# Cross-attention kernel: last key chunk computed with the value projection, and prompt logits taken from the score matmul

A Trainium2 kernel in Tile, reviewed for correctness before it was run.

## The reference

~~~python
import numpy as np
import jax
import jax.numpy as jnp
def _softmax(x, axis=-1):
    return jax.nn.softmax(x, axis=axis)
def _gelu(x):
    return jax.nn.gelu(x, approximate=True)
def _silu(x):
    return jax.nn.silu(x)
def _sigmoid(x):
    return jax.nn.sigmoid(x)
def _layernorm(x, axis=-1, eps=1e-05):
    m = jnp.mean(x, axis=axis, keepdims=True)
    v = jnp.var(x, axis=axis, keepdims=True)
    return (x - m) / jnp.sqrt(v + eps)
def _scatter_add(tgt, idx, src, axis=0):
    return tgt.at[idx].add(src)
def _segment_sum(src, seg, n):
    return jax.ops.segment_sum(src, seg, n)
kernel_name = 'mk_xattn_seq_d1_seqx_r4_088bf2'
def setup_inputs(seed: int=0):
    np.random.seed(seed)
    _w = jnp.asarray
    def _rec_inputs():
        import jax
        import jax.numpy as jnp
        _rk = jax.random.key(seed)
        x = -0.000719 + 1.001 * jax.random.normal(jax.random.fold_in(_rk, 1), (8, 112, 320), jnp.float32)
        _lenS = 112 - jax.random.randint(jax.random.fold_in(_rk, 7), (8,), 0, max(1, 112 // 4) + 1, jnp.int32)
        _lenS2 = 375 - jax.random.randint(jax.random.fold_in(_rk, 8), (8,), 0, max(1, 375 // 4) + 1, jnp.int32)
        _ctx_2048P = jax.random.normal(jax.random.fold_in(_rk, 11), (8, 16, 512), jnp.float32)
        _ctx_2048c = jax.random.dirichlet(jax.random.fold_in(_rk, 511), 0.3 * jnp.ones((16,), jnp.float32), (8, 375))
        _ctx_2048t = jnp.einsum('bsk,bkd->bsd', _ctx_2048c, _ctx_2048P)
        _ctx_2048t = _ctx_2048t * jax.lax.rsqrt(jnp.mean(jnp.square(_ctx_2048t)) + 1e-12) * 0.953939
        ctx_2048 = 0.00257118 + 0.99863 * (_ctx_2048t + 0.3 * jax.random.normal(jax.random.fold_in(_rk, 611), (8, 375, 512), jnp.float32))
        fside_S_0 = jax.random.uniform(jax.random.fold_in(_rk, 12), (112,), jnp.float32, 0.0, 0.999706)
        return (x, ctx_2048, fside_S_0)
    x, ctx_2048, fside_S_0 = _rec_inputs()
    def _L0_xattn_setup():
        import jax, jax.numpy as jnp
        import numpy as np
        HEADS = 20
        NUM_TOKENS = 4
        IP_SCALE = 1.0
        SEM_SCALE = 0.5
        RESCALE = 1.0
        EPS = 1e-12
        def _l2norm(x, axis=-1):
            n = jnp.sqrt(jnp.sum(x * x, axis=axis, keepdims=True))
            return x / jnp.maximum(n, EPS)
        key = jax.random.key(seed)
        ks = jax.random.split(key, 10)
        B, S, C = (2, 256, 320)
        T, E = (81, 512)
        inp = {'hidden_states': jax.random.normal(ks[0], (B, S, C), jnp.float32), 'encoder_hidden_states': jax.random.normal(ks[1], (B, T, E), jnp.float32), 'spatial_mask': jax.random.uniform(ks[2], (S,), jnp.float32), 'W_q': jax.random.normal(ks[3], (C, C), jnp.float32) * C ** (-0.5), 'W_k': jax.random.normal(ks[4], (E, C), jnp.float32) * E ** (-0.5), 'W_v': jax.random.normal(ks[5], (E, C), jnp.float32) * E ** (-0.5), 'W_k_ip': jax.random.normal(ks[6], (E, C), jnp.float32) * E ** (-0.5), 'W_v_ip': jax.random.normal(ks[7], (E, C), jnp.float32) * E ** (-0.5), 'W_out': jax.random.normal(ks[8], (C, C), jnp.float32) * C ** (-0.5), 'b_out': jnp.zeros((C,), jnp.float32)}
        return inp
    _L0_xattn_all = _L0_xattn_setup()
    _L0_xattn_in = {k: v for k, v in _L0_xattn_all.items() if k in ('W_q', 'W_k', 'W_v', 'W_k_ip', 'W_v_ip', 'W_out', 'b_out')}
    del _L0_xattn_all
    return {'x': x, 'ctx_2048': ctx_2048, 'fside_S_0': fside_S_0, 'L0_xattn_W_q': _L0_xattn_in['W_q'], 'L0_xattn_W_k': _L0_xattn_in['W_k'], 'L0_xattn_W_v': _L0_xattn_in['W_v'], 'L0_xattn_W_k_ip': _L0_xattn_in['W_k_ip'], 'L0_xattn_W_v_ip': _L0_xattn_in['W_v_ip'], 'L0_xattn_W_out': _L0_xattn_in['W_out'], 'L0_xattn_b_out': _L0_xattn_in['b_out']}
def reference(x, ctx_2048, fside_S_0, L0_xattn_W_q, L0_xattn_W_k, L0_xattn_W_v, L0_xattn_W_k_ip, L0_xattn_W_v_ip, L0_xattn_W_out, L0_xattn_b_out):
    import jax
    import jax.numpy as jnp
    def _L0_xattn_ref(hidden_states, encoder_hidden_states, spatial_mask, W_q, W_k, W_v, W_k_ip, W_v_ip, W_out, b_out):
        import jax, jax.numpy as jnp
        import numpy as np
        HEADS = 20
        NUM_TOKENS = 4
        IP_SCALE = 1.0
        SEM_SCALE = 0.5
        RESCALE = 1.0
        EPS = 1e-12
        def _l2norm(x, axis=-1):
            n = jnp.sqrt(jnp.sum(x * x, axis=axis, keepdims=True))
            return x / jnp.maximum(n, EPS)
        B, S, C = hidden_states.shape
        H = HEADS
        Dh = C // H
        attn_scale = Dh ** (-0.5)
        residual = hidden_states
        text_ehs = encoder_hidden_states[:, :-NUM_TOKENS]
        ip_ehs = encoder_hidden_states[:, -NUM_TOKENS:]
        def heads(x):
            return x.reshape(B, -1, H, Dh).transpose(0, 2, 1, 3)
        q = heads(hidden_states @ W_q)
        k_t = heads(text_ehs @ W_k)
        v_t = heads(text_ehs @ W_v)
        scores_t = jnp.einsum('bhsd,bhtd->bhst', q, k_t) * attn_scale
        probs_t = jax.nn.softmax(scores_t, axis=-1)
        text_out = jnp.einsum('bhst,bhtd->bhsd', probs_t, v_t)
        text_out = text_out.transpose(0, 2, 1, 3).reshape(B, S, C)
        k_ip = heads(ip_ehs @ W_k_ip)
        v_ip = heads(ip_ehs @ W_v_ip)
        attn_scores = jnp.einsum('bhsd,bhnd->bhsn', q, k_ip) * attn_scale
        qsem = jnp.einsum('bhst,bte->bhse', probs_t, text_ehs)
        qsem = _l2norm(qsem)
        ip_n = _l2norm(ip_ehs)
        sem = jnp.einsum('bhse,bne->bhsn', qsem, ip_n)
        sem = jax.lax.stop_gradient(sem)
        fused = attn_scores + SEM_SCALE * sem
        probs_ip = jax.nn.softmax(fused, axis=-1)
        probs_ip = probs_ip * spatial_mask[None, None, :, None]
        ip_out = jnp.einsum('bhsn,bhnd->bhsd', probs_ip, v_ip)
        ip_out = ip_out.transpose(0, 2, 1, 3).reshape(B, S, C)
        out = text_out + IP_SCALE * ip_out
        out = out @ W_out + b_out
        out = out + residual
        return out / RESCALE
    x = _L0_xattn_ref(x, ctx_2048, fside_S_0, L0_xattn_W_q, L0_xattn_W_k, L0_xattn_W_v, L0_xattn_W_k_ip, L0_xattn_W_v_ip, L0_xattn_W_out, L0_xattn_b_out)
    return x
_drawn_inputs = setup_inputs
def setup_inputs(seed=0):
    import zlib
    import numpy as np
    out = dict(_drawn_inputs(seed))
    spreads = {'L0_xattn_b_out': (0.0, 0.1)}
    factors = {}
    for name, (base, spread) in spreads.items():
        noise = np.random.default_rng([zlib.crc32(name.encode()), seed]).standard_normal(out[name].shape)
        drawn = base * np.exp(spread * noise) if base else spread * noise
        out[name] = jnp.asarray(drawn.astype(out[name].dtype))
    for name, factor in factors.items():
        out[name] = (out[name] * factor).astype(out[name].dtype)
    return out
~~~

## The kernel before

This version passed the check below.

~~~python
from contextlib import ExitStack
import concourse.bass as bass
import concourse.tile as tile
from concourse import mybir
from concourse.masks import make_identity
from concourse._compat import with_exitstack
F32 = mybir.dt.float32
AF = mybir.ActivationFunctionType
ALU = mybir.AluOpType
AX = mybir.AxisListType
HEADS = 20
NIP = 4
SEM_SCALE = 0.5
EPS = 1e-12
@with_exitstack
def kernel_body(
    ctx: ExitStack,
    tc: tile.TileContext,
    x: bass.AP,
    ehs: bass.AP,
    smask: bass.AP,
    w_q: bass.AP,
    w_k: bass.AP,
    w_v: bass.AP,
    w_k_ip: bass.AP,
    w_v_ip: bass.AP,
    w_out: bass.AP,
    b_out: bass.AP,
    out: bass.AP,
):
    nc = tc.nc
    P = 128
    B, S, C = x.shape
    T, E = ehs.shape[1:]
    H = HEADS
    D = C // H
    TT = T - NIP
    NT = (T + P - 1) // P
    TP = NT * P
    NE = E // P
    HC = P // D
    NC = (C + P - 1) // P
    CP = NC * P
    RG = 32
    HN = H * NIP
    VW = NIP + 1 + D
    UW = TT + VW
    UV = UW - D
    SCALE = D ** -0.5
    N = B * NIP
    GROUP = 4
    NG = H // GROUP
    BLK = TP // RG
    QN = P // RG
    WC = [UW - c * P for c in range(NT)]
    OFF = [QN * sum(WC[:c]) for c in range(NT)]
    UCOL = QN * sum(WC)
    GCOL = [sum(UV - k * P for k in range(c)) for c in range(NT + 1)]
    assert (H, D, NC, NT, P) == (20, 16, 3, 3, 128) and RG == 2 * D
    groups = [[i * HC + 2 * a + r for a in range(GROUP)] for i in range(2) for r in range(2)]
    groups.append([2 * HC + a for a in range(GROUP)])
    const = ctx.enter_context(tc.tile_pool(name="const", bufs=1))
    io = ctx.enter_context(tc.tile_pool(name="io", bufs=2))
    work = ctx.enter_context(tc.tile_pool(name="work", bufs=2))
    small = ctx.enter_context(tc.tile_pool(name="small", bufs=3))
    dram = ctx.enter_context(tc.tile_pool(name="dram", bufs=2, space=bass.MemoryType.DRAM))
    ps_qd = ctx.enter_context(tc.tile_pool(name="ps_qd", bufs=4, space=bass.MemoryType.PSUM))
    ps_sc = ctx.enter_context(tc.tile_pool(name="ps_sc", bufs=2, space=bass.MemoryType.PSUM))
    ps_mm = ctx.enter_context(tc.tile_pool(name="ps_mm", bufs=2, space=bass.MemoryType.PSUM))
    def bank(name, spare=False):
        if spare:
            return ps_sc.tile([P, 512], F32, tag="sc", name=name)
        return ps_mm.tile([P, 512], F32, tag="mm", name=name)
    engines = {mybir.EngineType.PE, mybir.EngineType.SP, mybir.EngineType.DVE}
    ctx.enter_context(tc.manual_schedule(engines=engines))
    prologue = ctx.enter_context(ExitStack())
    prologue.enter_context(tc.manual_schedule())
    x_sb = const.tile([S, B, C], F32, tag="x_sb", name="x_sb")
    wq_sb = const.tile([P, NC, CP], F32, tag="wq_sb", name="wq_sb")
    wk_sb = const.tile([P, NE, CP], F32, tag="wk_sb", name="wk_sb")
    wv_sb = const.tile([P, NE, C], F32, tag="wv_sb", name="wv_sb")
    wip = work.tile([P, UCOL], F32, tag="u", name="wip")
    wkip_sb = wip[:, : NE * CP].rearrange("p (e f) -> p e f", f=CP)
    wvip_sb = wip[:, NE * CP : NE * (CP + C)].rearrange("p (e f) -> p e f", f=C)
    wo_sb = const.tile([P, NC, C], F32, tag="wo_sb", name="wo_sb")
    ip_sb = const.tile([N, E], F32, tag="ip_sb", name="ip_sb")
    sm_sb = const.tile([S, 1], F32, tag="sm_sb", name="sm_sb")
    bias_sb = const.tile([S, C], F32, tag="bias_sb", name="bias_sb")
    FULL = C // P
    REST = C - FULL * P
    def load_channels(eng, t, w):
        eng.dma_start(t[:, :FULL, :C], w[: FULL * P, :].rearrange("(i p) f -> p i f", p=P))
        eng.dma_start(t[:REST, FULL, :C], w[FULL * P :, :])
    def load_embed(eng, t, w):
        eng.dma_start(t[:, :, :C], w.rearrange("(e p) f -> p e f", p=P))
    def spread(eng, t):
        v = t[:, :, FULL * P :].rearrange("p k (a r d) -> p k a r d", r=2, d=D)
        for a in (3, 2, 1):
            eng.tensor_copy(v[:, :, a, 0, :], v[:, :, a // 2, a % 2, :])
        eng.memset(v[:, :, :, 1, :], 0.0)
    def load_ctx(b):
        ct = io.tile([P, NT, E], F32, tag="ct", name=f"ct_{b}")
        for c in range(NT):
            rows = min(P, T - c * P)
            some = rows - rows % 16
            nc.sync.dma_start(ct[:some, c, :], ehs[b, c * P : c * P + some, :])
            if some < rows:
                nc.sync.dma_start(ct[some:rows, c, :], ehs[b, c * P + some : c * P + rows, :])
        return ct
    loaded = {0: load_ctx(0)}
    nc.scalar.dma_start(ip_sb, ehs[:, TT:, :])
    nc.scalar.dma_start(x_sb[:, 0, :], x[0])
    load_channels(nc.scalar, wq_sb, w_q)
    load_embed(nc.sync, wk_sb, w_k)
    wv_in = work.tile([P, BLK, P], F32, tag="xgT", name="wv_in")
    wv_in = wv_in.rearrange("p j k -> p (j k)")[:, : NE * C].rearrange("p (e f) -> p e f", f=C)
    load_embed(nc.sync, wv_in, w_v)
    ident = const.tile([P, P], F32, tag="ident", name="ident")
    make_identity(nc, ident)
    nc.gpsimd.memset(wq_sb[REST:, FULL, :], 0.0)
    half = const.tile([P, P], F32, tag="half", name="half")
    nc.gpsimd.memset(half, 1.0)
    for q in range(QN):
        nc.gpsimd.memset(half[q * RG : (q + 1) * RG, q * RG : (q + 1) * RG], 0.5)
    hmask = const.tile([P, HC], F32, tag="hmask", name="hmask")
    nc.vector.tensor_reduce(
        hmask, ident.rearrange("p (h d) -> p h d", d=D), AX.X, ALU.add
    )
    nc.vector.tensor_scalar_mul(hmask, hmask, SCALE)
    emask = const.tile([P, 2], F32, tag="emask", name="emask")
    nc.vector.tensor_reduce(
        emask, hmask.rearrange("p (g r) -> p r g", r=2), AX.X, ALU.add
    )
    ug = const.tile([P, GCOL[NT]], F32, tag="ug", name="ug")
    for c in range(NT):
        nc.gpsimd.memset(ug[:, GCOL[c + 1] - 1 : GCOL[c + 1]], 1.0)
    NX = 2
    x_ring = []
    for i in range(NX):
        xt = const.tile([P, QN, TP], F32, tag=f"xg_{i}", name=f"xg_{i}")
        nc.gpsimd.memset(xt, 0.0)
        x_ring.append(xt)
    attn_ring = []
    for i in range(2):
        attn_ring.append(const.tile([S, CP], F32, tag=f"attn_{i}", name=f"attn_{i}"))
    def more_constants():
        nc.gpsimd.memset(wo_sb[REST:, FULL, :], 0.0)
        for at in attn_ring:
            nc.gpsimd.memset(at[:, C:], 0.0)
    ipT = const.tile([P, NE, N], F32, tag="ipT", name="ipT")
    ipnT = const.tile([P, NE, N], F32, tag="ipnT", name="ipnT")
    kipb = const.tile([P, NC, B, HC, NIP], F32, tag="kipb", name="kipb")
    vipd = dram.tile([N, C], F32, tag="vipd", name="vipd", bufs=1)
    def order_values():
        wv_by = wv_sb.rearrange("p e (a g d) -> p e a g d", g=NG, d=D)
        for i in range(FULL):
            nc.vector.tensor_copy(
                wv_by[:, :, :, 2 * i : 2 * i + 2, :],
                wv_in[:, :, i * P : (i + 1) * P].rearrange("p e (a r d) -> p e a r d", r=2, d=D),
            )
        nc.vector.tensor_copy(
            wv_by[:, :, :, 2 * FULL, :],
            wv_in[:, :, FULL * P :].rearrange("p e (a d) -> p e a d", d=D),
        )
    def normalised_prompts():
        sq = work.tile([N, E], F32, tag="ipn", name="ipsq", bufs=1)
        ss = small.tile([N, 1], F32, tag="ipss", name="ipss", bufs=1)
        nc.vector.tensor_tensor_reduce(
            out=sq, in0=ip_sb, in1=ip_sb, scale=1.0, scalar=0.0, op0=ALU.mult, op1=ALU.add,
            accum_out=ss,
        )
        nc.vector.tensor_scalar_max(ss, ss, EPS * EPS)
        rn = small.tile([N, 1], F32, tag="iprn", name="iprn", bufs=1)
        nc.scalar.activation(rn, ss, AF.Sqrt)
        nc.vector.reciprocal(rn, rn)
        ipn = work.tile([N, E], F32, tag="ipn", name="ipn", bufs=1)
        nc.vector.tensor_scalar(ipn, ip_sb, rn, 0.5, op0=ALU.mult, op1=ALU.mult)
        yield
        for src, dst, n in ((ipn, ipnT, "n"), (ip_sb, ipT, "r")):
            ps = bank(f"ps_ipT{n}")
            for e in range(NE):
                nc.tensor.transpose(
                    ps[:, e * N : (e + 1) * N], src[:, e * P : (e + 1) * P], ident[:N, :N]
                )
            nc.vector.tensor_copy(
                dst, ps[:, : NE * N].rearrange("p (e n) -> p e n", n=N)
            )
        yield
    def prompt_projections():
        for i in range(NC):
            ps = bank(f"ps_kip{i}")
            for e in range(NE):
                nc.tensor.matmul(
                    ps[:, :N],
                    wkip_sb[:, e, i * P : (i + 1) * P],
                    ipT[:, e, :],
                    start=(e == 0),
                    stop=(e == NE - 1),
                )
            kip = work.tile([P, N], F32, tag="kip", name=f"kip_{i}")
            nc.scalar.copy(kip, ps[:, :N])
            nc.vector.tensor_tensor(
                kipb[:, i],
                kip.rearrange("p (b n) -> p b n", n=NIP).unsqueeze(2).to_broadcast([P, B, HC, NIP]),
                hmask.unsqueeze(1).unsqueeze(3).to_broadcast([P, B, HC, NIP]),
                ALU.mult,
            )
            yield
        ps = bank("ps_vip")
        for e in range(NE):
            nc.tensor.matmul(
                ps[:N, :C], ipT[:, e, :], wvip_sb[:, e, :], start=(e == 0), stop=(e == NE - 1)
            )
        vip = work.tile([N, C], F32, tag="vip", name="vip", bufs=1)
        nc.scalar.copy(vip, ps[:N, :C])
        yield
        nc.sync.dma_start(vipd, vip)
        yield
    queries = {}
    pairs = [[0]] + [list(range(b, min(b + 2, B))) for b in range(1, B, 2)]
    def project_queries(bs):
        n = len(bs)
        xT = work.tile([P, NC, 2 * S], F32, tag="xT", name=f"xT_{bs[0]}", bufs=1)
        qT = work.tile([P, NC, 2 * S], F32, tag="qT", name=f"qT_{bs[0]}", bufs=2)
        qm = work.tile([P, NC, 2, 2 * S], F32, tag="qm", name=f"qm_{bs[0]}", bufs=2)
        for j, b in enumerate(bs):
            queries[b] = (qT, qm, j)
        nc.gpsimd.memset(xT[REST:, FULL, :], 0.0)
        for i in range(NC):
            cn = min(P, C - i * P)
            ps = bank(f"ps_x_{bs[0]}_{i}", spare=bs[0] > 1 and i == 0)
            for j, b in enumerate(bs):
                nc.tensor.transpose(
                    ps[:cn, j * S : (j + 1) * S], x_sb[:, b, i * P : i * P + cn], ident[:S, :S]
                )
            nc.scalar.copy(xT[:cn, i, : n * S], ps[:cn, : n * S])
            yield
        for i in range(NC):
            ps = bank(f"ps_q_{bs[0]}_{i}")
            for j in range(NC):
                nc.tensor.matmul(
                    ps[:, : n * S],
                    wq_sb[:, j, i * P : (i + 1) * P],
                    xT[:, j, : n * S],
                    start=(j == 0),
                    stop=(j == NC - 1),
                )
            for r in range(2 if i < FULL else 1):
                nc.vector.tensor_scalar_mul(
                    qm[:, i, r, : n * S], ps[:, : n * S], emask[:, r : r + 1]
                )
            nc.scalar.copy(qT[:, i, : n * S], ps[:, : n * S])
            yield
    st = {}
    def load_next(b):
        if 2 <= b < B:
            loaded[b] = load_ctx(b)
    def begin(b):
        s = st[b] = dict(ct=loaded.pop(b))
        s["ctxT"] = work.tile([P, NE, TP], F32, tag="ctxT", name=f"ctxT_{b}")
        nc.gpsimd.memset(s["ctxT"][:, :, T:], 0.0)
        s["kT"] = work.tile([P, NC, TT], F32, tag="kT", name=f"kT_{b}")
        s["ud"] = dram.tile([P, GCOL[NT]], F32, tag="ud", name=f"ud_{b}")
        s["vext"] = work.tile([P, NT, GROUP, NG, D], F32, tag="vext", name=f"vext_{b}", bufs=1)
        s["vd"] = dram.tile([TP, C], F32, tag="vd", name=f"vd_{b}")
        s["u"] = work.tile([P, UCOL], F32, tag="u", name=f"u_{b}")
        s["vr"] = work.tile([P, BLK, NG, D], F32, tag="vr", name=f"vr_{b}")
        s["ipl"] = work.tile([S, H, NIP], F32, tag="ipl", name=f"ipl_{b}")
        s["ss"] = work.tile([S, H], F32, tag="ss", name=f"ss_{b}")
        s["pvs"] = work.tile([S, H, VW], F32, tag="pvs", name=f"pvs_{b}")
        s["vip"] = work.tile([S, NIP, H, D], F32, tag="vipb", name=f"vip_{b}")
    def region(b, c):
        w = WC[c]
        return st[b]["u"][:, OFF[c] : OFF[c] + QN * w].rearrange("p (q w) -> p q w", w=w)
    def transposed_context(b):
        begin(b)
        s = st[b]
        ct, ctxT = s["ct"], s["ctxT"]
        for c in range(NT):
            rows = min(P, TT - c * P)
            ps = bank(f"ps_c_{b}_{c}", spare=b > 1 and c == 2)
            for e in range(NE):
                nc.tensor.transpose(
                    ps[:, e * P : e * P + rows],
                    ct[:rows, c, e * P : (e + 1) * P],
                    ident[:rows, :rows],
                )
            o = ctxT[:, :, c * P : c * P + rows]
            i = ps.rearrange("p (e t) -> p e t", t=P)[:, :, :rows]
            if c % 2 and b < 2:
                nc.vector.tensor_copy(o, i)
            else:
                nc.scalar.copy(o, i)
            yield
    def gram(b):
        ctxT = st[b]["ctxT"]
        nc.gpsimd.tensor_copy(ctxT[:, :, TT:T], ipnT[:, :, b * NIP : (b + 1) * NIP])
        for c in range(NT):
            t0 = c * P
            k = min(P, TT - t0)
            ps = bank(f"ps_g_{b}_{c}")
            for e in range(NE):
                nc.tensor.matmul(
                    ps[:, : T - t0],
                    ctxT[:, e, t0 : t0 + P],
                    ctxT[:, e, t0:T],
                    start=(e == 0),
                    stop=(e == NE - 1),
                )
            g = ug[:, GCOL[c] : GCOL[c] + T - t0]
            nc.scalar.mul(g, ps[:, : T - t0], 2.0)
            nc.gpsimd.tensor_tensor(g[:, :k], g[:, :k], half[:, :k], ALU.mult)
            yield
    def gram_to_dram(b, c0=0, c1=NT):
        cols = slice(GCOL[c0], GCOL[c1])
        nc.sync.dma_start(st[b]["ud"][:, cols], ug[:, cols])
    def gram_to_groups(b, chunks):
        s = st[b]
        for c in chunks:
            for a in range(GROUP):
                nc.sync.dma_start(
                    region(b, c)[a * RG : (a + 1) * RG, :, : UV - c * P],
                    s["ud"][:, GCOL[c] : GCOL[c + 1]].rearrange("(q i) t -> i q t", i=RG),
                )
    def keys(b):
        s = st[b]
        for i in range(NC):
            ps = bank(f"ps_k_{b}_{i}")
            for e in range(NE):
                nc.tensor.matmul(
                    ps[:, :TT],
                    wk_sb[:, e, i * P : (i + 1) * P],
                    s["ctxT"][:, e, :TT],
                    start=(e == 0),
                    stop=(e == NE - 1),
                )
            nc.scalar.copy(s["kT"][:, i, :], ps[:, :TT])
            yield
    def values(b):
        s = st[b]
        ctxT, vext = s["ctxT"], s["vext"]
        for c in range(NT):
            ps = bank(f"ps_v_{b}_{c}")
            for e in range(NE):
                nc.tensor.matmul(
                    ps[:, :C],
                    ctxT[:, e, c * P : (c + 1) * P],
                    wv_sb[:, e, :],
                    start=(e == 0),
                    stop=(e == NE - 1),
                )
            nc.scalar.copy(vext[:, c].rearrange("p a g d -> p (a g d)"), ps[:, :C])
            yield
    def values_to_dram(b, eng):
        eng.dma_start(
            st[b]["vd"].rearrange("(c p) x -> p c x", p=P),
            st[b]["vext"].rearrange("p c a g d -> p c (a g d)"),
        )
    def values_to_groups(b, eng):
        s = st[b]
        w = NG * D
        for a in range(GROUP):
            eng.dma_start(
                s["vr"][a * RG : (a + 1) * RG].rearrange("p j g d -> p j (g d)"),
                s["vd"][:, a * w : (a + 1) * w].rearrange("(j i) x -> i j x", i=RG),
            )
    def prompt_values(b):
        nc.sync.dma_start(
            st[b]["vip"].rearrange("p n h d -> p (n h d)"),
            vipd[b * NIP : (b + 1) * NIP, :].rearrange("n c -> (n c)").partition_broadcast(S),
        )
    def placed(b, g):
        s = st[b]
        for c in range(NT):
            nc.gpsimd.tensor_copy(
                region(b, c)[:, :, UV - c * P :], s["vr"][:, c * QN : (c + 1) * QN, g, :]
            )
    def prompt_logits(b):
        s = st[b]
        qT, _, j = queries[b]
        ps = bank(f"ps_ip_{b}")
        for i in range(NC):
            heads = slice(0, HC, 1) if i < FULL else slice(0, HC, 2)
            hn = min(HC, H - i * HC)
            nc.tensor.matmul(
                ps[:S, i * HC * NIP : (i * HC + hn) * NIP],
                qT[:, i, j * S : (j + 1) * S],
                kipb[:, i, b, heads, :],
                start=True,
                stop=True,
            )
        nc.scalar.copy(s["ipl"], ps[:S, :HN].rearrange("p (h n) -> p h n", n=NIP))
        yield
    def scores(b, g, a):
        s = st[b]
        _, qm, j = queries[b]
        i, r = g // 2, g % 2
        ps = ps_sc.tile([P, 512], F32, tag="sc", name=f"ps_s_{b}_{g}_{a}")
        nc.tensor.matmul(
            ps[:S, :TT],
            qm[a * RG : (a + 1) * RG, i, r, j * S : (j + 1) * S],
            s["kT"][a * RG : (a + 1) * RG, i, :],
            start=True,
            stop=True,
        )
        s["sc", g, a] = ps
    def probabilities(b, g, a):
        s = st[b]
        ps = s.pop(("sc", g, a))
        nmx = small.tile([S, 1], F32, tag="nmx", name=f"nmx_{b}_{g}_{a}", bufs=4)
        nc.vector.tensor_reduce(nmx, ps[:S, :TT], AX.X, ALU.max, negate=True)
        if a == 0:
            s["p", g] = work.tile([S, GROUP, TT], F32, tag="p", name=f"p_{b}_{g}", bufs=3)
        p = s["p", g][:, a, :]
        nc.scalar.activation(p, ps[:S, :TT], AF.Exp, bias=nmx)
        xg = x_ring[(b * NG + g) % NX]
        nc.sync.dma_start(
            xg[a * RG : a * RG + S // QN, :, :TT], p
        )
    def transposed(b, g):
        xg = x_ring[(b * NG + g) % NX]
        xT = work.tile([P, BLK, P], F32, tag="xgT", name=f"xgT_{b}_{g}")
        nc.vector.transpose(
            xT.rearrange("p j (k q) -> p q j k", q=QN),
            xg.rearrange("p q (j k) -> p q j k", k=RG),
        )
        st[b]["xT", g] = xT
    def multiplied(b, g):
        s = st[b]
        xT = s.pop(("xT", g))
        banks = []
        for a in range(GROUP):
            if b == B - 1 and (g * GROUP + a) % 6 >= 4:
                banks.append(bank(f"ps_qd_{b}_{g}_{a}"))
            else:
                banks.append(ps_qd.tile([P, 512], F32, tag="qd", name=f"ps_qd_{b}_{g}_{a}"))
        for j in range(BLK):
            c, q = j // QN, j % QN
            for a in range(GROUP):
                nc.tensor.matmul(
                    banks[a][:S, j * RG : UW],
                    xT[a * RG : (a + 1) * RG, j, :S],
                    region(b, c)[a * RG : (a + 1) * RG, q, q * RG :],
                    start=(j == 0),
                    stop=(j == BLK - 1),
                )
            yield
        s["qd", g] = banks
    def reduced(b, g):
        s = st[b]
        for a, (h, ps) in enumerate(zip(groups[g], s.pop(("qd", g)))):
            nc.scalar.copy(s["pvs"][:, h, :], ps[:S, TT:UW])
            junk = small.tile([S, TT], F32, tag="junk", name=f"junk_{b}_{h}", bufs=1)
            nc.vector.tensor_tensor_reduce(
                out=junk,
                in0=ps[:S, :TT],
                in1=s["p", g][:, a, :],
                scale=1.0,
                scalar=0.0,
                op0=ALU.mult,
                op1=ALU.add,
                accum_out=s["ss"][:, h : h + 1],
            )
        del s["p", g]
    def finish(b, heads=(0, H), eng=None, late=False):
        s = st[b]
        eng = eng or nc.gpsimd
        h0, h1 = heads
        n = h1 - h0
        part = slice(h0, h1)
        def sm(name):
            return small.tile([S, H], F32, tag=name, name=f"{name}_{b}_{h0}", bufs=2)[:, :n]
        def sm4(name):
            return small.tile([S, H, NIP], F32, tag=name, name=f"{name}_{b}_{h0}", bufs=2)[:, :n]
        def over_ip(t):
            return t.unsqueeze(2).to_broadcast([S, n, NIP])
        pvs = s["pvs"][:, part]
        if not late:
            s["xb"] = work.tile([S, C], F32, tag="xb", name=f"xb_{b}", bufs=1)
            nc.gpsimd.tensor_tensor(s["xb"], x_sb[:, b, :], bias_sb, ALU.add)
        z = sm("z")
        nc.vector.tensor_copy(z, pvs[:, :, NIP])
        z2 = sm("z2")
        nc.vector.scalar_tensor_tensor(z2, z, EPS * EPS, z, ALU.mult, ALU.mult)
        rn = sm("rn")
        nc.vector.tensor_tensor(rn, s["ss"][:, part], z2, ALU.max)
        nc.scalar.activation(rn, rn, AF.Sqrt)
        nc.vector.reciprocal(rn, rn)
        zr = sm("zr")
        nc.vector.reciprocal(zr, z)
        attn = attn_ring[b % 2]
        ah = attn[:, :C].rearrange("p (h d) -> p h d", d=D)[:, part]
        eng.tensor_tensor(
            ah, pvs[:, :, NIP + 1 :], zr.unsqueeze(2).to_broadcast([S, n, D]), ALU.mult
        )
        fu = sm4("fu")
        nc.vector.tensor_tensor(fu, pvs[:, :, :NIP], over_ip(rn), ALU.mult)
        nc.vector.scalar_tensor_tensor(fu, fu, SEM_SCALE, s["ipl"][:, part], ALU.mult, ALU.add)
        mx = sm("mx")
        nc.vector.tensor_reduce(mx, fu, AX.X, ALU.max)
        nc.vector.tensor_tensor(fu, fu, over_ip(mx), ALU.subtract)
        ex = sm4("ex")
        nc.scalar.activation(ex, fu, AF.Exp)
        yield
        sx = sm("sx")
        nc.vector.tensor_reduce(sx, ex, AX.X, ALU.add)
        rx = sm("rx")
        nc.vector.reciprocal(rx, sx)
        nc.vector.tensor_scalar_mul(rx, rx, sm_sb)
        w = sm4("w")
        nc.vector.tensor_tensor(w, ex, over_ip(rx), ALU.mult)
        wv = work.tile([S, NIP, H, D], F32, tag="wv", name=f"wv_{b}_{h0}", bufs=1)[:, :, :n]
        eng.tensor_tensor(
            wv,
            s["vip"][:, :, part],
            w.rearrange("p h n -> p n h").unsqueeze(3).to_broadcast([S, NIP, n, D]),
            ALU.mult,
        )
        eng.tensor_tensor(wv[:, :2], wv[:, :2], wv[:, 2:], ALU.add)
        eng.tensor_tensor(ah, ah, wv[:, 0], ALU.add)
        eng.tensor_tensor(ah, ah, wv[:, 1], ALU.add)
        yield
        i0, i1 = h0 * D // P, -(-h1 * D // P)
        ps = bank(f"ps_a_{b}_{h0}")
        for i in range(i0, i1):
            nc.tensor.transpose(
                ps[:, i * S : (i + 1) * S], attn[:, i * P : (i + 1) * P], ident[:S, :S]
            )
        aT = work.tile([P, NC, S], F32, tag="aT", name=f"aT_{b}_{h0}")
        nc.scalar.copy(
            aT[:, i0:i1], ps[:, i0 * S : i1 * S].rearrange("p (i s) -> p i s", s=S)
        )
        yield
        if not late:
            s["o"] = bank(f"ps_o_{b}", spare=b < B - 1)
        ps = s["o"]
        for i in range(i0, i1):
            nc.tensor.matmul(
                ps[:S, :C], aT[:, i, :], wo_sb[:, i, :], start=(i == 0), stop=(i == NC - 1)
            )
        if h1 < H:
            yield
            return
        ob = work.tile([S, C], F32, tag="ob", name=f"ob_{b}", bufs=1)
        nc.vector.tensor_tensor(ob, ps[:S, :C], s["xb"], ALU.add)
        yield
        nc.sync.dma_start(out[b], ob)
        del st[b]
        yield
    def drain(*gens):
        for gen in gens:
            for _ in gen:
                pass
    LEAD = 2
    steps = [(b, g) for b in range(B) for g in range(NG)]
    gens = {}
    def run(key, make, pieces=1):
        if key not in gens:
            gens[key] = make()
        for _ in range(pieces):
            next(gens[key], None)
    def between(b, g):
        nb = b + 1
        new = nb < B
        later = [bs for bs in pairs if bs[0] == (nb if b == 0 else nb + 1)]
        if g == 0:
            if b == 0:
                run(("pp",), None)
            if new:
                run(("g", nb), lambda: gram(nb), 3)
            if b > 0:
                run(("f", b - 1), lambda: finish(b - 1))
        if g == 1:
            if new:
                run(("v", nb), lambda: values(nb), 2)
            run(("t", b), lambda: prompt_logits(b))
            if b > 0:
                run(("f", b - 1), None)
        if g == 2 and new:
            run(("v", nb), None)
            run(("k", nb), lambda: keys(nb))
        if g == 3:
            if new:
                run(("k", nb), None, 2)
            if b > 0:
                run(("f", b - 1), None)
        if g == 4:
            if nb + 1 < B:
                run(("c", nb + 1), lambda: transposed_context(nb + 1), 3)
            if b > 0:
                run(("f", b - 1), None)
        if b == 0 and g in (1, 2) or b > 0 and g == 4:
            for bs in later:
                run(("q", bs[0]), lambda: project_queries(bs), 3 if b == 0 else 6)
    prompts = normalised_prompts()
    context = transposed_context(0)
    products = gram(0)
    next(prompts)
    next(context)
    next(context)
    next(prompts)
    next(context)
    order_values()
    for c in range(NT):
        next(products)
        gram_to_dram(0, c, c + 1)
    load_embed(nc.sync, wkip_sb, w_k_ip)
    loaded[1] = load_ctx(1)
    spread(nc.gpsimd, wq_sb)
    spread(nc.gpsimd, wk_sb)
    drain(project_queries(pairs[0]))
    run(("k", 0), lambda: keys(0))
    gram_to_groups(0, range(NT))
    for a in (0, 1):
        scores(0, 0, a)
        probabilities(0, 0, a)
    run(("v", 0), lambda: values(0))
    for a in (2, 3):
        scores(0, 0, a)
        probabilities(0, 0, a)
    run(("v", 0), None, 2)
    values_to_dram(0, nc.scalar)
    for a in (0, 1):
        scores(0, 1, a)
        probabilities(0, 1, a)
    run(("k", 0), None)
    for a in (2, 3):
        scores(0, 1, a)
        probabilities(0, 1, a)
    values_to_groups(0, nc.scalar)
    transposed(0, 0)
    run(("k", 0), None)
    spread(nc.gpsimd, wkip_sb)
    load_embed(nc.sync, wvip_sb, w_v_ip)
    nc.sync.dma_start(x_sb[:, 1:5, :], x[1:5].rearrange("b s c -> s b c"))
    load_channels(nc.sync, wo_sb, w_out)
    nc.sync.dma_start(sm_sb, smask.unsqueeze(1))
    nc.sync.dma_start(bias_sb, b_out.partition_broadcast(S))
    nc.sync.dma_start(x_sb[:, 5:, :], x[5:].rearrange("b s c -> s b c"))
    drain(transposed_context(1))
    run(("pp",), prompt_projections, 3)
    placed(0, 0)
    more_constants()
    prologue.close()
    for n, (b, g) in enumerate(steps):
        coming = steps[n + LEAD] if n + LEAD < len(steps) else None
        for j, _ in enumerate(multiplied(b, g)):
            at = {0: (0, 1), 4: (2, 3)}.get(j, ())
            for a in at if coming else ():
                scores(*coming, a)
                probabilities(*coming, a)
            if j == 2 and n + 1 < len(steps):
                transposed(*steps[n + 1])
        reduced(b, g)
        if n + 1 < len(steps):
            placed(*steps[n + 1])
        new = b + 1 < B
        if g == 0 and b > 1:
            run(("f", b - 2), None)
        if new:
            if g == 1:
                gram_to_dram(b + 1)
                load_next(b + 2)
            elif g == 2:
                gram_to_groups(b + 1, (0, 1))
            elif g == 3:
                gram_to_groups(b + 1, (2,))
                values_to_dram(b + 1, nc.sync)
        if g == 1 and b == 0:
            run(("pp",), None)
        if g == 2:
            prompt_values(b)
        between(b, g)
        if g == 3 and new:
            values_to_groups(b + 1, nc.sync)
        if g == 3 and not new:
            first = finish(b, (0, FULL * HC))
            next(first)
            next(first)
    run(("f", B - 2), None)
    drain(first)
    drain(finish(B - 1, (FULL * HC, H), nc.vector, late=True))
_INS = [
    "x",
    "ctx_2048",
    "fside_S_0",
    "L0_xattn_W_q",
    "L0_xattn_W_k",
    "L0_xattn_W_v",
    "L0_xattn_W_k_ip",
    "L0_xattn_W_v_ip",
    "L0_xattn_W_out",
    "L0_xattn_b_out",
]
_OUTS = [((8, 112, 320), "float32")]
def kernel(**inputs):
    import numpy as _np
    import concourse.bacc as _bacc
    import concourse.tile as _tile
    from concourse import mybir as _mybir
    from concourse.bass_utils import run_bass_kernel_spmd as _run
    nc = _bacc.Bacc("TRN2", target_bir_lowering=False, num_devices=1)
    arrays, args = {}, []
    for name in _INS:
        a = _np.ascontiguousarray(inputs[name])
        arrays[f"in_{name}_dram"] = a
        args.append(
            nc.dram_tensor(
                f"in_{name}_dram", a.shape, _mybir.dt.from_np(a.dtype), kind="ExternalInput"
            ).ap()
        )
    for i, (shape, dtype) in enumerate(_OUTS):
        dt = _mybir.dt.from_np(_np.dtype(dtype))
        args.append(nc.dram_tensor(f"out_{i}_dram", shape, dt, kind="ExternalOutput").ap())
    with _tile.TileContext(nc) as tc:
        kernel_body(tc, *args)
    r = _run(nc, [arrays], core_ids=[0])
    got = tuple(r.results[0][f"out_{i}_dram"] for i in range(len(_OUTS)))
    return got[0]
~~~

## The change

The change takes TensorE work out of each batch. The last 64 key channels become extra columns of the value projection (`wv_sb` grows to `C + REST`) and are then transposed into the third chunk of `kT` through a small zero-padded ring, `k3_ring`. The projected prompt keys are kept in `kip_sb`, and four columns per batch are appended to `kT`. For every batch after the first, the score matmul therefore also yields the prompt logits, and only batch 0 still needs `qT`, `kipb` and `prompt_logits`.

~~~diff
--- before.py
+++ after.py
@@ -40,8 +40,10 @@
     NE = E // P
     HC = P // D
     NC = (C + P - 1) // P
     CP = NC * P
+    FULL = C // P
+    REST = C - FULL * P
     RG = 32
     HN = H * NIP
     VW = NIP + 1 + D
     UW = TT + VW
@@ -77,18 +79,16 @@
     prologue.enter_context(tc.manual_schedule())
     x_sb = const.tile([S, B, C], F32, tag="x_sb", name="x_sb")
     wq_sb = const.tile([P, NC, CP], F32, tag="wq_sb", name="wq_sb")
     wk_sb = const.tile([P, NE, CP], F32, tag="wk_sb", name="wk_sb")
-    wv_sb = const.tile([P, NE, C], F32, tag="wv_sb", name="wv_sb")
+    wv_sb = const.tile([P, NE, C + REST], F32, tag="wv_sb", name="wv_sb")
     wip = work.tile([P, UCOL], F32, tag="u", name="wip")
     wkip_sb = wip[:, : NE * CP].rearrange("p (e f) -> p e f", f=CP)
     wvip_sb = wip[:, NE * CP : NE * (CP + C)].rearrange("p (e f) -> p e f", f=C)
     wo_sb = const.tile([P, NC, C], F32, tag="wo_sb", name="wo_sb")
     ip_sb = const.tile([N, E], F32, tag="ip_sb", name="ip_sb")
     sm_sb = const.tile([S, 1], F32, tag="sm_sb", name="sm_sb")
     bias_sb = const.tile([S, C], F32, tag="bias_sb", name="bias_sb")
-    FULL = C // P
-    REST = C - FULL * P
     def load_channels(eng, t, w):
         eng.dma_start(t[:, :FULL, :C], w[: FULL * P, :].rearrange("(i p) f -> p i f", p=P))
         eng.dma_start(t[:REST, FULL, :C], w[FULL * P :, :])
     def load_embed(eng, t, w):
@@ -142,18 +142,22 @@
         x_ring.append(xt)
     attn_ring = []
     for i in range(2):
         attn_ring.append(const.tile([S, CP], F32, tag=f"attn_{i}", name=f"attn_{i}"))
+    k3_ring = []
+    for i in range(2):
+        k3_ring.append(const.tile([P, NT, GROUP, 2, D], F32, tag=f"k3_{i}", name=f"k3_{i}"))
     def more_constants():
         nc.gpsimd.memset(wo_sb[REST:, FULL, :], 0.0)
         for at in attn_ring:
             nc.gpsimd.memset(at[:, C:], 0.0)
     ipT = const.tile([P, NE, N], F32, tag="ipT", name="ipT")
     ipnT = const.tile([P, NE, N], F32, tag="ipnT", name="ipnT")
-    kipb = const.tile([P, NC, B, HC, NIP], F32, tag="kipb", name="kipb")
+    kip_sb = const.tile([P, NC, N], F32, tag="kip_sb", name="kip_sb")
+    kipb = const.tile([P, NC, HC, NIP], F32, tag="kipb", name="kipb")
     vipd = dram.tile([N, C], F32, tag="vipd", name="vipd", bufs=1)
     def order_values():
-        wv_by = wv_sb.rearrange("p e (a g d) -> p e a g d", g=NG, d=D)
+        wv_by = wv_sb[:, :, :C].rearrange("p e (a g d) -> p e a g d", g=NG, d=D)
         for i in range(FULL):
             nc.vector.tensor_copy(
                 wv_by[:, :, :, 2 * i : 2 * i + 2, :],
                 wv_in[:, :, i * P : (i + 1) * P].rearrange("p e (a r d) -> p e a r d", r=2, d=D),
@@ -161,8 +165,10 @@
         nc.vector.tensor_copy(
             wv_by[:, :, :, 2 * FULL, :],
             wv_in[:, :, FULL * P :].rearrange("p e (a d) -> p e a d", d=D),
         )
+    def last_keys():
+        nc.gpsimd.tensor_copy(wv_sb[:, :, C:], wk_sb[:, :, FULL * P : C])
     def normalised_prompts():
         sq = work.tile([N, E], F32, tag="ipn", name="ipsq", bufs=1)
         ss = small.tile([N, 1], F32, tag="ipss", name="ipss", bufs=1)
         nc.vector.tensor_tensor_reduce(
@@ -196,17 +202,16 @@
                     ipT[:, e, :],
                     start=(e == 0),
                     stop=(e == NE - 1),
                 )
-            kip = work.tile([P, N], F32, tag="kip", name=f"kip_{i}")
-            nc.scalar.copy(kip, ps[:, :N])
-            nc.vector.tensor_tensor(
-                kipb[:, i],
-                kip.rearrange("p (b n) -> p b n", n=NIP).unsqueeze(2).to_broadcast([P, B, HC, NIP]),
-                hmask.unsqueeze(1).unsqueeze(3).to_broadcast([P, B, HC, NIP]),
-                ALU.mult,
-            )
-            yield
+            nc.scalar.copy(kip_sb[:, i], ps[:, :N])
+            yield
+        nc.vector.tensor_tensor(
+            kipb,
+            kip_sb[:, :, :NIP].unsqueeze(2).to_broadcast([P, NC, HC, NIP]),
+            hmask.unsqueeze(1).unsqueeze(3).to_broadcast([P, NC, HC, NIP]),
+            ALU.mult,
+        )
         ps = bank("ps_vip")
         for e in range(NE):
             nc.tensor.matmul(
                 ps[:N, :C], ipT[:, e, :], wvip_sb[:, e, :], start=(e == 0), stop=(e == NE - 1)
@@ -220,9 +225,9 @@
     pairs = [[0]] + [list(range(b, min(b + 2, B))) for b in range(1, B, 2)]
     def project_queries(bs):
         n = len(bs)
         xT = work.tile([P, NC, 2 * S], F32, tag="xT", name=f"xT_{bs[0]}", bufs=1)
-        qT = work.tile([P, NC, 2 * S], F32, tag="qT", name=f"qT_{bs[0]}", bufs=2)
+        qT = work.tile([P, NC, S], F32, tag="qT", name="qT", bufs=1) if bs[0] == 0 else None
         qm = work.tile([P, NC, 2, 2 * S], F32, tag="qm", name=f"qm_{bs[0]}", bufs=2)
         for j, b in enumerate(bs):
             queries[b] = (qT, qm, j)
         nc.gpsimd.memset(xT[REST:, FULL, :], 0.0)
@@ -248,9 +253,10 @@
             for r in range(2 if i < FULL else 1):
                 nc.vector.tensor_scalar_mul(
                     qm[:, i, r, : n * S], ps[:, : n * S], emask[:, r : r + 1]
                 )
-            nc.scalar.copy(qT[:, i, : n * S], ps[:, : n * S])
+            if qT is not None:
+                nc.scalar.copy(qT[:, i, :], ps[:, :S])
             yield
     st = {}
     def load_next(b):
         if 2 <= b < B:
@@ -258,11 +264,13 @@
     def begin(b):
         s = st[b] = dict(ct=loaded.pop(b))
         s["ctxT"] = work.tile([P, NE, TP], F32, tag="ctxT", name=f"ctxT_{b}")
         nc.gpsimd.memset(s["ctxT"][:, :, T:], 0.0)
-        s["kT"] = work.tile([P, NC, TT], F32, tag="kT", name=f"kT_{b}")
+        s["kT"] = work.tile([P, NC, T], F32, tag="kT", name=f"kT_{b}")
+        if b > 0:
+            nc.gpsimd.tensor_copy(s["kT"][:, :, TT:], kip_sb[:, :, b * NIP : (b + 1) * NIP])
         s["ud"] = dram.tile([P, GCOL[NT]], F32, tag="ud", name=f"ud_{b}")
-        s["vext"] = work.tile([P, NT, GROUP, NG, D], F32, tag="vext", name=f"vext_{b}", bufs=1)
+        s["vext"] = work.tile([P, NT, C + REST], F32, tag="vext", name=f"vext_{b}", bufs=1)
         s["vd"] = dram.tile([TP, C], F32, tag="vd", name=f"vd_{b}")
         s["u"] = work.tile([P, UCOL], F32, tag="u", name=f"u_{b}")
         s["vr"] = work.tile([P, BLK, NG, D], F32, tag="vr", name=f"vr_{b}")
         s["ipl"] = work.tile([S, H, NIP], F32, tag="ipl", name=f"ipl_{b}")
@@ -323,9 +331,9 @@
                     s["ud"][:, GCOL[c] : GCOL[c + 1]].rearrange("(q i) t -> i q t", i=RG),
                 )
     def keys(b):
         s = st[b]
-        for i in range(NC):
+        for i in range(FULL):
             ps = bank(f"ps_k_{b}_{i}")
             for e in range(NE):
                 nc.tensor.matmul(
                     ps[:, :TT],
@@ -333,29 +341,45 @@
                     s["ctxT"][:, e, :TT],
                     start=(e == 0),
                     stop=(e == NE - 1),
                 )
-            nc.scalar.copy(s["kT"][:, i, :], ps[:, :TT])
-            yield
+            nc.scalar.copy(s["kT"][:, i, :TT], ps[:, :TT])
+            yield
+        k3 = k3_ring[b % 2]
+        ps = bank(f"ps_k_{b}_{FULL}")
+        for c in range(NT):
+            rows = min(P, TT - c * P)
+            nc.tensor.transpose(
+                ps[:, c * P : c * P + rows],
+                k3[:rows, c].rearrange("p a r d -> p (a r d)"),
+                ident[:rows, :rows],
+            )
+        nc.scalar.copy(s["kT"][:, FULL, :TT], ps[:, :TT])
+        yield
     def values(b):
         s = st[b]
         ctxT, vext = s["ctxT"], s["vext"]
         for c in range(NT):
             ps = bank(f"ps_v_{b}_{c}")
             for e in range(NE):
                 nc.tensor.matmul(
-                    ps[:, :C],
+                    ps[:, : C + REST],
                     ctxT[:, e, c * P : (c + 1) * P],
                     wv_sb[:, e, :],
                     start=(e == 0),
                     stop=(e == NE - 1),
                 )
-            nc.scalar.copy(vext[:, c].rearrange("p a g d -> p (a g d)"), ps[:, :C])
+            nc.scalar.copy(vext[:, c], ps[:, : C + REST])
+            if c == NT - 1:
+                nc.gpsimd.tensor_copy(
+                    k3_ring[b % 2][:, :, :, 0, :],
+                    vext[:, :, C:].rearrange("p c (a d) -> p c a d", d=D),
+                )
             yield
     def values_to_dram(b, eng):
         eng.dma_start(
             st[b]["vd"].rearrange("(c p) x -> p c x", p=P),
-            st[b]["vext"].rearrange("p c a g d -> p c (a g d)"),
+            st[b]["vext"][:, :, :C],
         )
     def values_to_groups(b, eng):
         s = st[b]
         w = NG * D
@@ -376,17 +400,17 @@
                 region(b, c)[:, :, UV - c * P :], s["vr"][:, c * QN : (c + 1) * QN, g, :]
             )
     def prompt_logits(b):
         s = st[b]
-        qT, _, j = queries[b]
+        qT = queries[b][0]
         ps = bank(f"ps_ip_{b}")
         for i in range(NC):
             heads = slice(0, HC, 1) if i < FULL else slice(0, HC, 2)
             hn = min(HC, H - i * HC)
             nc.tensor.matmul(
                 ps[:S, i * HC * NIP : (i * HC + hn) * NIP],
-                qT[:, i, j * S : (j + 1) * S],
-                kipb[:, i, b, heads, :],
+                qT[:, i, :],
+                kipb[:, i, heads, :],
                 start=True,
                 stop=True,
             )
         nc.scalar.copy(s["ipl"], ps[:S, :HN].rearrange("p (h n) -> p h n", n=NIP))
@@ -395,12 +419,13 @@
         s = st[b]
         _, qm, j = queries[b]
         i, r = g // 2, g % 2
         ps = ps_sc.tile([P, 512], F32, tag="sc", name=f"ps_s_{b}_{g}_{a}")
+        cols = T if b > 0 else TT
         nc.tensor.matmul(
-            ps[:S, :TT],
+            ps[:S, :cols],
             qm[a * RG : (a + 1) * RG, i, r, j * S : (j + 1) * S],
-            s["kT"][a * RG : (a + 1) * RG, i, :],
+            s["kT"][a * RG : (a + 1) * RG, i, :cols],
             start=True,
             stop=True,
         )
         s["sc", g, a] = ps
@@ -412,8 +437,10 @@
         if a == 0:
             s["p", g] = work.tile([S, GROUP, TT], F32, tag="p", name=f"p_{b}_{g}", bufs=3)
         p = s["p", g][:, a, :]
         nc.scalar.activation(p, ps[:S, :TT], AF.Exp, bias=nmx)
+        if b > 0:
+            nc.scalar.copy(s["ipl"][:, groups[g][a], :], ps[:S, TT:T])
         xg = x_ring[(b * NG + g) % NX]
         nc.sync.dma_start(
             xg[a * RG : a * RG + S // QN, :, :TT], p
         )
@@ -572,9 +599,10 @@
                 run(("f", b - 1), lambda: finish(b - 1))
         if g == 1:
             if new:
                 run(("v", nb), lambda: values(nb), 2)
-            run(("t", b), lambda: prompt_logits(b))
+            if b == 0:
+                run(("t", b), lambda: prompt_logits(b))
             if b > 0:
                 run(("f", b - 1), None)
         if g == 2 and new:
             run(("v", nb), None)
@@ -606,9 +634,11 @@
         gram_to_dram(0, c, c + 1)
     load_embed(nc.sync, wkip_sb, w_k_ip)
     loaded[1] = load_ctx(1)
     spread(nc.gpsimd, wq_sb)
-    spread(nc.gpsimd, wk_sb)
+    last_keys()
+    for k3 in k3_ring:
+        nc.gpsimd.memset(k3[:, :, :, 1, :], 0.0)
     drain(project_queries(pairs[0]))
     run(("k", 0), lambda: keys(0))
     gram_to_groups(0, range(NT))
     for a in (0, 1):
~~~

## The check

The check is the build for the chip, then a run in the instruction-level simulator with its race detector on. The run must end, and the outputs must be finite and agree with the reference within bounds. The ways it can end:

A. it passes
B. a data race: two accesses to the same memory (SBUF, PSUM or DRAM) that nothing orders, a PSUM bank conflict among them
C. a semaphore race: a wait that different increments can meet, or an increment or clear that is not ordered with a wait and can change what the wait sees
D. deadlock or hang: instructions wait on each other for ever, whether the build finds the cycle, the simulator stops, or the run times out
E. NaN or inf turns up in an output or on the way
F. wrong values: finite, but they differ from the reference by more than the check allows
G. a read of memory that was never written or still holds another tile's data, or an access out of bounds
H. the build refuses the kernel: no space, an operand or instruction that the hardware rules do not allow, or a check of the builder such as low-precision accumulation
I. the chip stops the program with an error

## The review, before the run

**Least trusted place: who writes `kip_sb` before `begin(1)` reads it.** `begin(b)` now contains `if b > 0: nc.gpsimd.tensor_copy(s["kT"][:, :, TT:], kip_sb[:, :, b * NIP : (b + 1) * NIP])`. It runs on the first `next` of `transposed_context(b)`. The only writer of `kip_sb` is `nc.scalar.copy(kip_sb[:, i], ps[:, :N])` in `prompt_projections`.

The end of the prologue, which the change leaves alone, reads `drain(transposed_context(1))` and then `run(("pp",), prompt_projections, 3)`. No earlier line starts `prompt_projections`. The copy for batch 1 is therefore issued before any of the three writes.

Dependencies follow the order in which the code issues accesses. The copy has no earlier writer to wait for, and the later ScalarE writes only become write-after-read successors of it. The prologue is under `tc.manual_schedule()`, so nothing moves the copy later. `kip_sb` is a `const` tile with no memset, so `kip_sb[:, :, 4:8]` has never been written when GpSimd reads it.

If the run went on, `kT_1[:, :, 371:375]` would hold NaN. `scores(1, g, a)` would carry it into `ps[:S, TT:T]`, `ipl_1` and finally `out[1]`. The old kernel had no such read: `kipb` was first read in `prompt_logits(0)`, inside the main loop. Batches 2 to 7 are sound, because `begin(2)` comes at step (0, 4), after the projections.

**Checked and found safe**
- `k3_ring`: the odd halves are zeroed in the prologue, and the even halves are written on the third piece of `values(b)`. The transposes are the third piece of `keys(b)`, issued later in the prologue and at g = 3 in the loop. Rows are 128, 128 and 115, which gives 371 columns in one bank.
- `wk_sb` without `spread`: `keys` reads only columns 0:256 and `last_keys` reads 256:320. The unwritten columns 320:384 are not read.
- `wv_sb`: `order_values` writes 0:320 and `last_keys` writes 320:384, both before `values(0)`. The output is 384 columns, under the 512 fp32 bank limit.
- `vext`: `values_to_dram` sends `[:, :, :C]`, which still matches `vd`.
- Layout of the last chunk: k3 puts head 16 + a at rows 32a to 32a + 15 with zeros behind it, the same as the spread `wq_sb` and `wkip_sb`.
- Scale: `qm` carries `SCALE` through `emask`, so the appended logits are scaled. Batch 0 gets it from `hmask` in `kipb`.
- Softmax: the maximum and the exponential still use `ps[:S, :TT]`, so the four extra columns stay out of the text softmax.
- `kT` slots: `kT_{b+2}` is first written at step (b, 4). The last scores of batch b were issued at step (b, 2), so two slots suffice.
- `ipl` slots: `ipl_{b+2}` is first written at step (b+1, 3), after `finish(b)` read `ipl_b` at (b+1, 0).
- Last batch: the early `finish` reads heads 0 to 15, and groups 0 to 3 are already in `ipl`.
- `qT` and `kipb` for batch 0: shapes `[P, 3, 112]` and `[P, 3, 8, 4]` agree with `prompt_logits`. The even-head slice for chunk 2 still matches the spread.
- PSUM: the "sc" tiles now have a matmul writer and one more ScalarE reader, all tracked. Column 375 is inside the bank.
- Space: the total is about 203 KiB per partition, roughly 1.6 KiB less than before. The SBUF page of the Trainium skill leaves about 208 KiB usable.
- Semaphores are all generated by the scheduler, and no manual waits were added.

The remaining doubt is only how the failure is reported: as a read of unwritten memory, as NaN, or by the builder when a tile is read before its first write.

A 2%, B 1%, C 1%, D 3%, E 13%, F 2%, G 72%, H 5%, I 1%.

Forecast: G.

## The result

The version read memory that it had not written, or went out of bounds.

~~~text
RuntimeError: Attempt to read data for sbuf tensor kip_sb_134 (id: 30) accessed memory that's uninitialized
~~~

## The repair

A later version passed the same check. Against the failing version:

~~~diff
--- before.py
+++ after.py
@@ -266,8 +266,6 @@
         s["ctxT"] = work.tile([P, NE, TP], F32, tag="ctxT", name=f"ctxT_{b}")
         nc.gpsimd.memset(s["ctxT"][:, :, T:], 0.0)
         s["kT"] = work.tile([P, NC, T], F32, tag="kT", name=f"kT_{b}")
-        if b > 0:
-            nc.gpsimd.tensor_copy(s["kT"][:, :, TT:], kip_sb[:, :, b * NIP : (b + 1) * NIP])
         s["ud"] = dram.tile([P, GCOL[NT]], F32, tag="ud", name=f"ud_{b}")
         s["vext"] = work.tile([P, NT, C + REST], F32, tag="vext", name=f"vext_{b}", bufs=1)
         s["vd"] = dram.tile([TP, C], F32, tag="vd", name=f"vd_{b}")
@@ -332,6 +330,8 @@
                 )
     def keys(b):
         s = st[b]
+        if b > 0:
+            nc.gpsimd.tensor_copy(s["kT"][:, :, TT:], kip_sb[:, :, b * NIP : (b + 1) * NIP])
         for i in range(FULL):
             ps = bank(f"ps_k_{b}_{i}")
             for e in range(NE):
~~~

## Which parts matter

Each of these was run through the same check:

- only the part of the repair at lines 269 to 270 (from `if b > 0:`) of the failing version: read memory that it had not written, or went out of bounds ("RuntimeError: Attempt to read data for sbuf tensor kT_1_380 (id: 61) accessed memory that's partially uninitialized")
- only the part of the repair at lines 335 to 335 (from `for i in range(FULL):`) of the failing version: read memory that it had not written, or went out of bounds, as before

## Why

**The fault.** The failing version reads the prompt keys too early. `begin(b)` holds `if b > 0:` and then `nc.gpsimd.tensor_copy(s["kT"][:, :, TT:], kip_sb[:, :, b * NIP : (b + 1) * NIP])`. `begin(b)` is the first statement of `transposed_context(b)`, so the copy is issued on the first `next` of that generator.

The only writer of `kip_sb` is `nc.scalar.copy(kip_sb[:, i], ps[:, :N])` in `prompt_projections`. It runs once per piece, for i = 0, 1 and 2.

The end of the prologue has these two lines in this order:
- `drain(transposed_context(1))`
- `run(("pp",), prompt_projections, 3)`

No earlier line starts `prompt_projections`. For b = 1 the copy therefore reads `kip_sb[:, :, 4:8]` before any of the three writes has been issued.

Dependencies are tracked in issue order. The copy has no earlier writer to wait for, and the later ScalarE writes must instead wait for the copy. `kip_sb` has no memset, so the simulator stops with "Attempt to read data for sbuf tensor kip_sb_134 (id: 30) accessed memory that's uninitialized".

The old kernel had no such order. It first read `kipb` in `prompt_logits(0)`, inside the main loop.

**The repair.** It moves the two lines from `begin` to the top of `keys(b)`.
- `keys(1)` is first advanced in `between(0, 2)`, after the prologue has run all three pieces that write `kip_sb`. The copy now has real writers to wait for.
- The move is still early enough. `scores(1, 0, a)` is the first reader of the appended columns. Step (1, 0) is number 5 counting from 0, and with `LEAD = 2` its scores are issued during step number 3, (0, 3). The copy is issued at the end of step (0, 2).
- For later batches `keys(b)` starts at (b - 1, 2), which precedes the scores of (b, 0) in the same way.

**The runs of the parts** show that both halves are needed.
- With only the removal, nothing writes `kT[:, :, 371:375]` for b > 0. The score matmul reads `cols = T` columns, and the run stops on `kT_1_380`, "partially uninitialized". The name `kT_1` comes from `name=f"kT_{b}"`, so this is batch 1.
- With only the added copy in `keys`, the early copy in `begin` remains and the run fails as before.

The repair is a cure and does not merely silence the check: the same bytes are copied, after they have been computed. A memset of `kip_sb` would silence the read but leave zeros as batch 1's prompt keys (not run). Running the three pieces of `prompt_projections` before `drain(transposed_context(1))` would also put the writes first (not run).

The parts of the change that do not concern the appended prompt keys have nothing to do with the fault. The wider `wv_sb`, `last_keys`, `k3_ring`, the transposed third key chunk, the single `qT` and the smaller `kipb` all stand unchanged in the passing version.

**Not settled.** The tool message names the tensor but neither the instruction nor the columns. That it is the copy for b = 1 follows from the issue order together with the runs of the parts.

## On a chip

It would do harm on a chip: by the code, the copy for batch 1 takes whatever bytes `kip_sb` holds before it is computed, so batch 1's prompt logits, and with them `out[1]`, would be wrong, unless those bytes happened to be the right keys, with no ordering error to show it. This rests on the code alone; no skill page says what unwritten SBUF contains, and no run on a chip is shown.

## The review in hindsight

The review named the cause and the letter. The deciding step was to look for the first caller of each generator: "The end of the prologue, which the change leaves alone, reads `drain(transposed_context(1))` and then `run(("pp",), prompt_projections, 3)`." It did not stop at the fact that `kip_sb` has a writer. It asked which statement was issued first, and it saw that tracked dependencies cannot order a read after a write issued later.

Its claim that batches 2 to 7 are sound agrees with the code: `begin(2)` comes at step (0, 4), after the projections.

One small flaw is that the total of "about 203 KiB per partition" is given without its sum, so a reader cannot check it. The stated saving of about 1.6 KiB does follow from the changed tile shapes and buffer counts.

## What to carry to other kernels

When a consumer moves into a setup routine that several callers share, find the earliest call of that routine and check that every producer has been issued before it, above all in a prologue built from generators. Automatic dependency tracking orders a read only after writes issued earlier; it cannot turn a read issued too early into a wait. When an operand is widened, check also that the new columns are written before the first wide read: with the early copy removed and no other writer added, the failure moved to `kT_1`.
